# A change to a kernel

A Trainium2 kernel in raw Bass. Each change is traced through the code before it is run; then its result is given, and at the end why.

## The inputs

The reference program's inputs, by name, type and shape:

~~~text
x: float32 [16, 100, 256]
ctx_1024: float32 [16, 361, 256]
mask_Bx1x1xS2_ff1: float32 [16, 1, 1, 361]
L0_xattn_wq: float32 [256, 256]
L0_xattn_bq: float32 [256]
L0_xattn_wk: float32 [256, 256]
L0_xattn_bk: float32 [256]
L0_xattn_wv: float32 [256, 256]
L0_xattn_bv: float32 [256]
L0_xattn_wo: float32 [256, 256]
L0_xattn_bo: float32 [256]
L0_ffn_norm_g: float32 [256]
L0_ffn_norm_b: float32 [256]
L0_ffn_slot_g: float32 [256]
L0_ffn_slot_b: float32 [256]
L0_ffn_scale: float32 [1]
L0_ffn_slot_embeds: float32 [16, 64, 256]
L0_ffn_Wg: float32 [16, 256, 512]
L0_ffn_bg: float32 [16, 512]
L0_ffn_Wu: float32 [16, 256, 512]
L0_ffn_bu: float32 [16, 512]
L0_ffn_Wd: float32 [16, 512, 256]
L0_ffn_bd: float32 [16, 256]
~~~

## The kernel

This version passes the check below. Parts that the changes do not touch are left out, as marked.

~~~python
from contextlib import ExitStack
import concourse.bass as bass
from concourse import mybir
ALU = mybir.AluOpType
ACT = mybir.ActivationFunctionType
AX = mybir.AxisListType
F32 = mybir.dt.float32
F32R = mybir.dt.float32r
BF16 = mybir.dt.bfloat16
F16 = mybir.dt.float16
P = 128
BANK = 512
B, N, S, D = 16, 100, 361, 256
H = 16
HD = D // H
SCALE_INV = HD ** 0.5
MASK_ADD = 1e9
LN_EPS = 1e-5
E, SL, F = 16, 64, 512
PRODUCTS = [(0, 0), (1, 0), (0, 1), (1, 1), (2, 0), (0, 2)]
KQ_LOADS = 2 * len(PRODUCTS) + 1
ROWS_A = HD * len(PRODUCTS) + 3
ROWS_B = ROWS_A + 2
KC, NKC = 121, 3
KLAST = S - KC * (NKC - 1)
HH = H // 2
HB = HH // 2
NHALF = 2 * NKC
NB = 2 * NHALF
NG = H // 2
NBUF = 3
SLOTS = 14
AT = {
    "rows": 0, "max": 0, "maxT": 9, "max_parts": 9,
    "low": 2, "pv": 3,
    "v": (0, 1, 2), "v_hi": (2, 3), "v_res": (2, 3), "v_mid": (3, 4),
    "sum": 0, "att_n": 1, "att": 2, "attT": 4, "attT_out": 5, "y": 6, "x1": 6,
    "k": (5, 8), "k_out": (6, 9), "ln": 3, "xl": 5, "xlT": 7, "xlT_out": 8,
    "q": 9, "q_out": 10, "kq_hi": 11, "kq_res": 11, "kq_mid": 12,
}
OW = 3 * HD + 1
V_GROUPS = [(0, 2), (2, 3)]
def kc_size(j):
    return KC if j < NKC - 1 else KLAST
def at(ap, b):
    v = ap[bass.ds(b, 1)]
    names = " ".join("abcd"[:len(v.shape) - 1])
    return v.rearrange(f"o {names} -> (o {names.split()[0]}) {' '.join(names.split()[1:])}")
def at_mid(t, b):
    return t[:, bass.ds(b, 1), :].rearrange("p o d -> p (o d)")
def v_part(t, r, j0, j1, kn):
    return t[0:kn, j0:j1, :, r * HD:(r + 1) * HD]
def v_heads(t, j0, j1, kn):
    return t[0:kn, j0:j1, :].rearrange("p j (h d) -> p j h d", d=HD)
def v_ps_heads(t, kn):
    return t[0:kn].rearrange("p j (h d) -> p j h d", d=HD)
SC = E * SL // P
SG = SC // 2
BH = B // 2
ROWS = BH * SL
FC = F // P
def bg_col(t, pair, e, c):
    return t[:, 0, bass.ds(2 * pair + e, 1), c]
def bu_col(t, pair, e, c):
    return t[:, 1, bass.ds(2 * pair + e, 1), c]
def attention_phase(nc, ctx, a, keep):
    x, ctxT, mask = a["x"], a["ctxT"], a["mask"]
    x1_all, x_all = keep["x1"], keep["xn"]
    ident = keep["ident"]
    def sb(name, shape, dt):
        return ctx.enter_context(nc.sbuf_tensor(name, shape, dt))
    def sem(name):
        return ctx.enter_context(nc.semaphore(name))
    def banks(name):
        return [ctx.enter_context(nc.psum_tensor(f"{name}{i}", [P, BANK], F32)) for i in range(2)]
    proj, rows_ps, cols_ps, out_ps = banks("at_proj"), banks("at_rows"), banks("at_cols"), banks("at_out")
    k_ps = [t[:, 0:S] for t in proj]
    xlT_ps = proj[0][:, 0:2 * N].rearrange("p (c n) -> p c n", c=2)
    q_ps = proj[0][:, 2 * N:4 * N].rearrange("p (c n) -> p c n", c=2)
    attT_ps = proj[1][:, 0:2 * N].rearrange("p (c n) -> p c n", c=2)
    maxT_ps = rows_ps[0][0:H, S:S + N]
    y_ps = proj[1][0:N, D:2 * D]
    v_ps = [proj[0][:, :].rearrange("p (j d) -> p j d", j=2), proj[1][:, D:2 * D].rearrange("p (j d) -> p j d", j=1)]
    o_ps = [t[0:N, 0:HH * OW].rearrange("p (h w) -> p h w", h=HH) for t in out_ps]
    w = {n: sb(f"w_{n}", [P, 2, D], F32) for n in ("q", "k", "v", "o")}
    bq, bk = sb("bq", [P, 2], F32), sb("bk", [P, 2], F32)
    bv, bo = sb("bv", [N, D], F32), sb("bo", [N, D], F32)
    mask_in, mask_f, mask_r = sb("mask_in", [B, S], F32), sb("mask_f", [B, S], F32), sb("mask_r", [B, S], F32)
    mask_p = sb("mask_p", [B, 3, S], BF16)
    cx = [sb(f"cx{i}", [P, 2, S], F32) for i in range(NBUF)]
    stats, mv, rstd = sb("stats", [N, 6], F32), sb("mv", [N, 2], F32), sb("rstd", [N, 1], F32)
    var_eps, neg_half = sb("var_eps", [N, 1], F32), keep["neg_half"]
    xl, xlT = sb("xl", [N, D], F32), sb("xlT", [P, 2, N], F32)
    kq_f, kq_r = sb("kq_f", [P, 2, S + N], F32), sb("kq_r", [P, 2, S + N], F32)
    kq_p = sb("kq_p", [P, 2, 3, S + N], BF16)
    kq = [sb(f"kq{i}", [ROWS_B, H, S + N], BF16) for i in range(NBUF)]
    v_r = sb("v_r", [KC, NKC, D], F32)
    v3 = [sb(f"v3_{i}", [KC, NKC, H, OW], BF16) for i in range(NBUF)]
    head_max = sb("head_max", [N, H], F32)
    max_p = sb("max_p", [H, 2, N], BF16)
    p_f = [sb(f"p_f{i}", [KC, HH, N], F32) for i in range(NHALF)]
    p_h = [sb(f"p_h{i}", [KC, HH, N], F16) for i in range(NHALF)]
    p_l = [sb(f"p_l{i}", [KC, HH, N], F16) for i in range(NHALF)]
    o_sum, r_den = sb("o_sum", [N, H, HD], F32), sb("r_den", [N, H], F32)
    att_n, att = sb("att_n", [N, H, HD], F32), sb("att", [N, D], F32)
    attT = sb("attT", [P, 2, N], F32)
    kq_dram = [nc.dram_tensor(f"kq_parts{i}", [D, 3, S + N], BF16, kind="Internal").ap() for i in range(NBUF)]
    mask_dram = nc.dram_tensor("mask_parts", [B, 3, S], BF16, kind="Internal").ap()
    max_dram = [nc.dram_tensor(f"max_parts{i}", [2, H, N], BF16, kind="Internal").ap() for i in range(NBUF)]
    w_in = {n: sem(f"w{n}_in") for n in w}
    vec_in, mask_ld = sem("vec_in"), sem("mask_ld")
    mask_step, mask_done, mask_stored = sem("mask_step"), sem("mask_done"), sem("mask_stored")
    rows_set, ones_set = sem("rows_set"), sem("ones_set")
    ctx_in, x_in, base_ready = [sem(f"ctx_in{i}") for i in range(3)], [sem(f"x_in{i}") for i in range(2)], sem("base_ready")
    ln_stats, ln_mv, ln_var, ln_rstd, xl_ready = sem("ln_stats"), sem("ln_mv"), sem("ln_var"), sem("ln_rstd"), sem("xl_ready")
    xlT_done, xlT_ready, q_done, k_done, v_done = sem("xlT_done"), sem("xlT_ready"), sem("q_done"), sem("k_done"), sem("v_done")
    k_f_ready, q_f_ready = sem("k_f_ready"), sem("q_f_ready")
    kq_hi, kq_res, kq_mid, kq_lo = sem("kq_hi"), sem("kq_res"), sem("kq_mid"), sem("kq_lo")
    parts_stored, kq_in = sem("parts_stored"), [sem(f"kq_in{i}") for i in range(NBUF)]
    v_hi, v_res, v_mid, v_lo = sem("v_hi"), sem("v_res"), sem("v_mid"), sem("v_lo")
    s_done, max_ready, maxT_done, max_hi, max_lo = sem("s_done"), sem("max_ready"), sem("maxT_done"), sem("max_hi"), sem("max_lo")
    max_stored, maxrow_in = sem("max_stored"), sem("maxrow_in")
    st_done, p_f_ready, p_hi, p_lo_dve, p_lo_pool, pv_done = (
        sem("st_done"), sem("p_f_ready"), sem("p_hi"), sem("p_lo_dve"), sem("p_lo_pool"), sem("pv_done"))
    osum_ready, rden_ready, attn_ready, att_ready = sem("osum_ready"), sem("rden_ready"), sem("attn_ready"), sem("att_ready")
    attT_done, attT_ready, y_done, x1_ready = sem("attT_done"), sem("attT_ready"), sem("y_done"), sem("x1_ready")
    def steps(eng, step):
        for t in range(-3, 2):
            step(t, t, 0)
        trips = (B - 6) // NBUF
        with eng.Fori(0, trips) as trip:
            for i in range(NBUF):
                step(NBUF * trip + 2 + i, 2 + i, trip)
        for t in range(NBUF * trips + 2, B + 1):
            step(t, t, 0)
    def stages(t):
        return 0 <= t - 1 < B, 0 <= t < B, 0 <= t + 1 < B, 0 <= t + 2 < B, t + 3 < B
    pool_halves = (1, 4)
    dve_halves = [i for i in range(NHALF) if i not in pool_halves]
    def wait_p_lo(eng, b, i):
        if i in pool_halves:
            eng.wait_ge(p_lo_pool, b * len(pool_halves) + pool_halves.index(i) + 1)
        else:
            eng.wait_ge(p_lo_dve, b * len(dve_halves) + dve_halves.index(i) + 1)
    def low_part(eng, e, b, t, i, done):
        kn = kc_size(i // 2)
        e.wait_ge(p_f_ready, NB * b + 2 * i + 2)
        e.wait_ge(p_hi, NB * b + 2 * i + 2)
        if t >= 1:
            e.wait_ge(pv_done, NHALF * (b - 1) + i + 1)
        eng.tensor_tensor(p_l[i][0:kn], p_f[i][0:kn], p_h[i][0:kn], ALU.subtract).then_inc(done, 1)
    waited = keep["waited"]
    block = ctx.enter_context(nc.Block())
    @block.sync
    def _(sp):
        def load_w(n):
            sp.dma_start(w[n][:], a["w" + n].rearrange("(c p) n -> p c n", p=P)).then_inc(w_in[n], 16)
        def load_ctx(n, par, done=ctx_in[2]):
            sp.dma_start(cx[par][:], at(ctxT, n).rearrange("(c p) k -> p c k", p=P)).then_inc(done, 16)
# ... lines 160 to 177 left out
        def step(b, t, trip):
            out, weights, maxima, values, keys = stages(t)
            if maxima:
                m, i = b + 1, (t + 1) % NBUF
                sp.wait_ge(max_hi, m + 1)
# ... lines 183 to 190 left out
            if keys:
                p, i = b + 3, (t + 3) % NBUF
                if weights:
                    sp.wait_ge(st_done, NB * (b + 1))
                sp.dma_start(kq[i][3 * 32:ROWS_A, :, 0:S],
                             at(mask_dram, p).rearrange("r (o k) -> r o k", o=1).broadcast_to([3, H, S])
                             ).then_inc(kq_in[i], 16)
                sp.wait_ge(kq_hi, p + 1)
                sp.wait_ge(kq_mid, p + 1)
                sp.wait_ge(kq_lo, p + 1)
                sp.dma_start(kq_dram[i].rearrange("(c p) r k -> p c r k", p=P), kq_p[:]).then_inc(parts_stored, 16)
                sp.wait_ge(parts_stored, 16 * p + 16)
                by_head = kq_dram[i].rearrange("(h d) r k -> d h r k", d=HD)
                for n, (kp, qp) in enumerate(PRODUCTS):
                    rows = slice(HD * n, HD * n + HD)
                    sp.dma_start(kq[i][rows, :, 0:S], by_head[:, :, kp, 0:S]).then_inc(kq_in[i], 16)
                    sp.dma_start(kq[i][rows, :, S:S + N], by_head[:, :, qp, S:S + N]).then_inc(kq_in[i], 16)
        steps(sp, step)
    @block.gpsimd
    def _(pool):
        def residual(lo, hi):
            nc.gpsimd.tensor_tensor(x1_all[:, lo:hi], x_all[:, lo:hi], bo[:].rearrange("p (o d) -> p o d", o=1).broadcast_to([N, hi - lo, D]),
                                    ALU.add).then_inc(base_ready, 1)
        def step(b, t, trip):
            out, weights, maxima, values, keys = stages(t)
            p, n, m = b + 3, b + 2, b + 1
            if keys:
                pool.wait_ge(ln_mv, p + 1)
                if t >= -2:
                    pool.wait_ge(xl_ready, p)
                pool.sem_inc(waited, 1)
                nc.gpsimd.tensor_scalar(var_eps[:], mv[:, 1:2], LN_EPS, None, ALU.add).then_inc(ln_var, 1)
                pool.wait_ge(ln_var, p + 1)
                nc.gpsimd.tensor_tensor(rstd[:], var_eps[:], neg_half[0:N, :], ALU.pow).then_inc(ln_rstd, 1)
            if weights:
                low_part(nc.gpsimd, pool, b, t, pool_halves[0], p_lo_pool)
            if values:
                for g, (j0, j1) in enumerate(V_GROUPS):
                    kn = KC if j1 < NKC else KLAST
                    pool.wait_ge(v_res, 2 * n + g + 1)
                    pool.wait_ge(v_mid, 2 * n + g + 1)
                    nc.gpsimd.tensor_tensor(v_part(v3[(t + 2) % NBUF], 2, j0, j1, kn), v_heads(v_r, j0, j1, kn),
                                            v_part(v3[(t + 2) % NBUF], 1, j0, j1, kn), ALU.subtract).then_inc(v_lo, 1)
            if weights:
                low_part(nc.gpsimd, pool, b, t, pool_halves[1], p_lo_pool)
            if keys:
                pool.wait_ge(kq_res, p + 1)
                pool.wait_ge(kq_mid, p + 1)
                if t >= -2:
                    pool.wait_ge(parts_stored, 16 * p)
                nc.gpsimd.tensor_tensor(kq_p[:, :, 2, :], kq_r[:], kq_p[:, :, 1, :], ALU.subtract).then_inc(kq_lo, 1)
            if t == -3:
                pool.wait_ge(vec_in, 64)
                pool.wait_ge(x_in[0], 16)
                residual(0, 4)
            if t == -2:
                pool.wait_ge(x_in[1], 16)
                residual(4, B)
        steps(pool, step)
    @block.vector
    def _(dve):
        for i in range(NBUF):
            dve.memset(kq[i][3 * 32:ROWS_B, :, :], 1.0).then_inc(rows_set, 1)
            dve.memset(v3[i][:, :, :, 3 * HD:OW], 1.0).then_inc(ones_set, 1)
        dve.wait_ge(mask_ld, 16)
        nc.vector.tensor_scalar(mask_f[:], mask_in[:], -1.0, MASK_ADD * SCALE_INV, ALU.add, ALU.mult).then_inc(mask_step, 1)
        dve.wait_ge(mask_step, 1)
        nc.vector.tensor_copy(mask_p[:, 0, :], mask_f[:]).then_inc(mask_step, 1)
        dve.wait_ge(mask_step, 2)
        nc.vector.tensor_tensor(mask_r[:], mask_f[:], mask_p[:, 0, :], ALU.subtract).then_inc(mask_step, 1)
        dve.wait_ge(mask_step, 3)
        nc.vector.tensor_copy(mask_p[:, 1, :], mask_r[:]).then_inc(mask_step, 1)
        dve.wait_ge(mask_step, 4)
        nc.vector.tensor_tensor(mask_p[:, 2, :], mask_r[:], mask_p[:, 1, :], ALU.subtract).then_inc(mask_done, 1)
        def step(b, t, trip):
            out, weights, maxima, values, keys = stages(t)
            p, n, m = b + 3, b + 2, b + 1
            def head_maxima(h):
                dve.wait_ge(s_done, H * m + h + 1)
                if h == 0 and t >= 0:
                    dve.wait_ge(maxT_done, m)
                nc.vector.tensor_reduce(head_max[:, h:h + 1], rows_ps[h % 2][0:N, 0:S], AX.X, ALU.max).then_inc(max_ready, 1)
            def value_rest(g):
                j0, j1 = V_GROUPS[g]
                kn = KC if j1 < NKC else KLAST
                dve.wait_ge(v_hi, 2 * n + g + 1)
                if t >= -1:
                    dve.wait_ge(v_lo, 2 * n)
                nc.vector.tensor_tensor(v_heads(v_r, j0, j1, kn), v_ps_heads(v_ps[g], kn),
                                        v_part(v3[(t + 2) % NBUF], 0, j0, j1, kn), ALU.subtract).then_inc(v_res, 1)
            for s in range(SLOTS):
                if maxima and s - AT["max"] in range(NG):
                    head_maxima(2 * (s - AT["max"]))
                    head_maxima(2 * (s - AT["max"]) + 1)
                for i in dve_halves:
                    if weights and s == AT["low"] + 2 * i:
                        low_part(nc.vector, dve, b, t, i, p_lo_dve)
                if s == AT["ln"] and keys:
                    dve.wait_ge(x_in[0 if t < 1 else 1], 16)
                    if t >= -2:
                        dve.wait_ge(ln_rstd, p)
                    nc.vector.bn_stats(stats[:], at_mid(x_all, p)).then_inc(ln_stats, 1)
                    dve.wait_ge(ln_stats, p + 1)
                    dve.sem_inc(waited, 1)
                    nc.vector.bn_aggr(mv[:], stats[:]).then_inc(ln_mv, 1)
                if s == AT["xl"] and keys:
                    dve.wait_ge(ln_rstd, p + 1)
                    if t >= -2:
                        dve.wait_ge(xlT_done, p)
                    nc.vector.tensor_scalar(xl[:], at_mid(x_all, p), mv[:, 0:1], rstd[:], ALU.subtract, ALU.mult).then_inc(xl_ready, 1)
                if s == AT["sum"] and out:
                    dve.wait_ge(pv_done, NHALF * b)
                    if t >= 2:
                        dve.wait_ge(attn_ready, b - 1)
                    for g in range(2):
                        hs = slice(HH * g, HH * g + HH)
                        nc.vector.tensor_reduce(o_sum[:, hs, :], o_ps[g][:, :, 0:3 * HD].rearrange("p h (r d) -> p h d r", r=3),
                                                AX.X, ALU.add).then_inc(osum_ready, 1)
                        nc.vector.reciprocal(r_den[:, hs], o_ps[g][:, :, 3 * HD]).then_inc(rden_ready, 1)
                if s == AT["att_n"] and out:
                    dve.wait_ge(osum_ready, 2 * b)
                    dve.wait_ge(rden_ready, 2 * b)
                    if t >= 2:
                        dve.wait_ge(att_ready, b - 1)
                    nc.vector.tensor_tensor(att_n[:], o_sum[:], r_den[:].rearrange("p (h o) -> p h o", o=1).broadcast_to([N, H, HD]),
                                            ALU.mult).then_inc(attn_ready, 1)
                if s == AT["att"] and out:
                    dve.wait_ge(attn_ready, b)
                    dve.wait_ge(vec_in, 64)
                    if t >= 2:
                        dve.wait_ge(attT_done, b - 1)
                    nc.vector.tensor_tensor(att[:], att_n[:].rearrange("p h d -> p (h d)"), bv[:], ALU.add).then_inc(att_ready, 1)
                if s == AT["kq_res"] and keys:
                    dve.wait_ge(kq_hi, p + 1)
                    if t >= -2:
                        dve.wait_ge(kq_lo, p)
                    nc.vector.tensor_tensor(kq_r[:], kq_f[:], kq_p[:, :, 0, :], ALU.subtract).then_inc(kq_res, 1)
                if s == AT["x1"] and out:
                    dve.wait_ge(y_done, b)
                    dve.wait_ge(base_ready, 2)
                    nc.vector.tensor_tensor(at_mid(x1_all, b - 1), y_ps, at_mid(x1_all, b - 1), ALU.add).then_inc(x1_ready, 1)
                if s == AT["max_parts"] and maxima:
                    dve.wait_ge(maxT_done, m + 1)
                    if t >= 0:
                        dve.wait_ge(max_stored, 16 * m)
                    nc.vector.tensor_scalar(max_p[:, 0, :], maxT_ps, -1.0, None, ALU.mult).then_inc(max_hi, 1)
                    dve.wait_ge(max_hi, m + 1)
                    nc.vector.scalar_tensor_tensor(max_p[:, 1, :], maxT_ps, -1.0, max_p[:, 0, :], ALU.mult, ALU.subtract).then_inc(max_lo, 1)
                for g in range(2):
                    if s == AT["v_res"][g] and values:
                        value_rest(g)
        steps(dve, step)
    @block.scalar
    def _(act):
        act.dma_start(mask_in[:], mask).then_inc(mask_ld, 16)
        act.wait_ge(vec_in, 64)
        def step(b, t, trip):
            out, weights, maxima, values, keys = stages(t)
            p, n, m = b + 3, b + 2, b + 1
            def keys_out(c):
                act.wait_ge(k_done, 2 * p + c + 1)
                if t >= -2:
                    act.wait_ge(kq_res, p)
                nc.scalar.activation(kq_f[:, c, 0:S], k_ps[c], ACT.Identity, bias=bk[:, c:c + 1]).then_inc(k_f_ready, 1)
            def value_hi(g):
                j0, j1 = V_GROUPS[g]
                kn = KC if j1 < NKC else KLAST
                act.wait_ge(v_done, 2 * n + g + 1)
                if t >= 1:
                    act.wait_ge(pv_done, NHALF * b)
                nc.scalar.activation(v_part(v3[(t + 2) % NBUF], 0, j0, j1, kn), v_ps_heads(v_ps[g], kn), ACT.Copy).then_inc(v_hi, 1)
            def value_mid(g):
                j0, j1 = V_GROUPS[g]
                kn = KC if j1 < NKC else KLAST
                act.wait_ge(v_res, 2 * n + g + 1)
                nc.scalar.activation(v_part(v3[(t + 2) % NBUF], 1, j0, j1, kn), v_heads(v_r, j0, j1, kn), ACT.Copy).then_inc(v_mid, 1)
            for s in range(SLOTS):
                if weights and s < NB:
                    i, kn = s // 2, kc_size(s // 4)
                    src = cols_ps[s % 2][0:kn, 0:HB * N].rearrange("p (h n) -> p h n", n=N)
                    hs = slice(HB * (s % 2), HB * (s % 2) + HB)
                    act.wait_ge(st_done, NB * b + s + 1)
                    if t >= 1:
                        wait_p_lo(act, b - 1, i)
                        act.wait_ge(pv_done, NHALF * (b - 1) + i + 1)
                    nc.scalar.activation(p_f[i][0:kn, hs], src, ACT.Exp, scale=1.0 / SCALE_INV).then_inc(p_f_ready, 1)
                    nc.scalar.activation(p_h[i][0:kn, hs], src, ACT.Exp, scale=1.0 / SCALE_INV).then_inc(p_hi, 1)
                if keys:
                    if s in AT["k_out"]:
                        keys_out(AT["k_out"].index(s))
                    if s == AT["xlT_out"]:
                        act.wait_ge(xlT_done, p + 1)
                        if t >= -2:
                            act.wait_ge(q_done, p)
                        nc.scalar.activation(xlT[:], xlT_ps, ACT.Copy).then_inc(xlT_ready, 1)
                    if s == AT["q_out"]:
                        act.wait_ge(q_done, p + 1)
                        for c in range(2):
                            nc.scalar.activation(kq_f[:, c, S:S + N], q_ps[:, c, :], ACT.Identity, bias=bq[:, c:c + 1]).then_inc(q_f_ready, 1)
                    if s == AT["kq_hi"]:
                        act.wait_ge(k_f_ready, 2 * p + 2)
                        act.wait_ge(q_f_ready, 2 * p + 2)
                        if t >= -2:
                            act.wait_ge(parts_stored, 16 * p)
                        nc.scalar.activation(kq_p[:, :, 0, :], kq_f[:], ACT.Copy).then_inc(kq_hi, 1)
                    if s == AT["kq_mid"]:
                        act.wait_ge(kq_res, p + 1)
                        nc.scalar.activation(kq_p[:, :, 1, :], kq_r[:], ACT.Copy).then_inc(kq_mid, 1)
                if out and s == AT["attT_out"]:
                    act.wait_ge(attT_done, b)
                    if t >= 2:
                        act.wait_ge(y_done, b - 1)
                    nc.scalar.activation(attT[:], attT_ps, ACT.Copy).then_inc(attT_ready, 1)
                if values:
                    for g in range(2):
                        if s == AT["v_hi"][g]:
                            value_hi(g)
                        if s == AT["v_mid"][g]:
                            value_mid(g)
        steps(act, step)
    @block.tensor
    def _(pe):
        pe.wait_ge(keep["ident_set"], 2)
        pe.wait_ge(rows_set, NBUF)
        pe.wait_ge(ones_set, NBUF)
        def step(b, t, trip):
            out, weights, maxima, values, keys = stages(t)
            p, n, m = b + 3, b + 2, b + 1
            def scores(h):
                if h == 0:
                    turn = trip + (t + 1) // NBUF
                    pe.wait_ge(kq_in[(t + 1) % NBUF], 16 * KQ_LOADS * (turn + 1))
                    if t >= 0:
                        pe.wait_ge(max_lo, m)
                if h >= 2 or t >= 0:
                    pe.wait_ge(max_ready, H * m + h - 1)
                k = kq[(t + 1) % NBUF]
                nc.tensor.matmul(rows_ps[h % 2][0:N, 0:S], k[0:ROWS_A, h, S:S + N], k[0:ROWS_A, h, 0:S],
                                 start=True, stop=True).then_inc(s_done, 1)
            def scores_t(u):
                j, kn = u // 4, kc_size(u // 4)
                if u == 0:
                    pe.wait_ge(maxrow_in, 16 * (b + 1))
                if u >= 2 or t >= 1:
                    pe.wait_ge(p_f_ready, NB * b + u - 1)
                    pe.wait_ge(p_hi, NB * b + u - 1)
                for e in range(HB):
                    h = (u % 4) * HB + e
                    mm = nc.tensor.matmul(cols_ps[u % 2][0:kn, e * N:e * N + N], kq[t % NBUF][0:ROWS_B, h, j * KC:j * KC + kn],
                                          kq[t % NBUF][0:ROWS_B, h, S:S + N], start=True, stop=True)
                mm.then_inc(st_done, 1)
            def weighted(i):
                j, kn = i // 2, kc_size(i // 2)
                if i == 0:
                    pe.wait_ge(v_lo, 2 * b + 2)
                    pe.wait_ge(v_mid, 2 * b + 2)
                    if t >= 1:
                        pe.wait_ge(osum_ready, 2 * b)
                        pe.wait_ge(rden_ready, 2 * b)
                wait_p_lo(pe, b, i)
                for e in range(HH):
                    h = (i % 2) * HH + e
                    for part, pt in enumerate((p_h, p_l)):
                        mm = nc.tensor.matmul(o_ps[i % 2][:, e, :], pt[i][0:kn, e, :], v3[t % NBUF][0:kn, j, h, :],
                                              start=(j == 0 and e == 0 and part == 0), stop=(j == NKC - 1 and part == 1),
                                              skip_group_check=True)
                mm.then_inc(pv_done, 1)
            def keys_proj(c):
                if c == 0:
                    if t == -3:
                        pe.wait_ge(w_in["k"], 16)
                    if t < -1:
                        pe.wait_ge(ctx_in[t + 3], 16)
                    else:
                        pe.wait_ge(ctx_in[2], 16 * (p - 1))
                if c == 1 and out:
                    pe.wait_ge(x1_ready, b)
                elif values:
                    pe.wait_ge(v_hi, 2 * n + c + 1)
                    pe.wait_ge(v_res, 2 * n + c + 1)
                cx_p = cx[(t + 3) % NBUF]
                for kc in range(2):
                    mm = nc.tensor.matmul(k_ps[c], w["k"][:, kc, c * P:(c + 1) * P], cx_p[:, kc, :], start=(kc == 0), stop=(kc == 1))
                mm.then_inc(k_done, 1)
            def values_proj(j):
                g = 0 if j < V_GROUPS[0][1] else 1
                kn = kc_size(j)
                if j == 0:
                    if t == -2:
                        pe.wait_ge(w_in["v"], 16)
                    pe.wait_ge(q_f_ready, 2 * n + 2)
                if g == 1:
                    pe.wait_ge(k_f_ready, 2 * n + 2)
                cx_n = cx[(t + 2) % NBUF]
                for kc in range(2):
                    mm = nc.tensor.matmul(v_ps[g][0:kn, j - V_GROUPS[g][0], :], cx_n[:, kc, j * KC:j * KC + kn], w["v"][:, kc, :],
                                          start=(kc == 0), stop=(kc == 1))
                if j == V_GROUPS[g][1] - 1:
                    mm.then_inc(v_done, 1)
            if weights:
                scores_t(0)
                scores_t(1)
            for s in range(SLOTS):
                if maxima and s - AT["rows"] in range(NG):
                    scores(2 * (s - AT["rows"]))
                    scores(2 * (s - AT["rows"]) + 1)
                if weights and s + 2 < NB:
                    scores_t(s + 2)
                if keys:
                    if s in AT["k"]:
                        keys_proj(AT["k"].index(s))
                    if s == AT["xlT"]:
                        pe.wait_ge(xl_ready, p + 1)
                        pe.wait_ge(k_f_ready, 2 * p + 1)
                        for c in range(2):
                            mm = nc.tensor.transpose(xlT_ps[:, c, :], xl[:, c * P:(c + 1) * P], ident[0:N, 0:N])
                        mm.then_inc(xlT_done, 1)
                    if s == AT["q"]:
                        if t == -3:
                            pe.wait_ge(w_in["q"], 16)
                        pe.wait_ge(xlT_ready, p + 1)
                        for c in range(2):
                            for kc in range(2):
                                mm = nc.tensor.matmul(q_ps[:, c, :], w["q"][:, kc, c * P:(c + 1) * P], xlT[:, kc, :], start=(kc == 0), stop=(kc == 1))
                        mm.then_inc(q_done, 1)
                if out:
                    if s == AT["attT"]:
                        pe.wait_ge(att_ready, b)
                        if values:
                            pe.wait_ge(v_hi, 2 * n + 2)
                            pe.wait_ge(v_res, 2 * n + 2)
                        else:
                            pe.wait_ge(x1_ready, b - 1)
                        for c in range(2):
                            mm = nc.tensor.transpose(attT_ps[:, c, :], att[:, c * P:(c + 1) * P], ident[0:N, 0:N])
                        mm.then_inc(attT_done, 1)
                    if s == AT["y"]:
                        if t == 1:
                            pe.wait_ge(w_in["o"], 16)
                        pe.wait_ge(attT_ready, b)
                        for kc in range(2):
                            mm = nc.tensor.matmul(y_ps, attT[:, kc, :], w["o"][:, kc, :], start=(kc == 0), stop=(kc == 1))
                        mm.then_inc(y_done, 1)
                if values and s in AT["v"]:
                    values_proj(AT["v"].index(s))
                if maxima:
                    if s == AT["maxT"]:
                        pe.wait_ge(max_ready, H * (m + 1))
                        nc.tensor.transpose(maxT_ps, head_max[:], ident[0:N, 0:N]).then_inc(maxT_done, 1)
                if weights and s - AT["pv"] in range(0, 2 * NHALF, 2):
                    weighted((s - AT["pv"]) // 2)
        steps(pe, step)
def routing_phase(nc, ctx, a, keep):
    x1_all, xn_all, ident, neg_half = keep["x1"], keep["xn"], keep["ident"], keep["neg_half"]
    combine_dram, dispatch_dram = keep["combine_dram"], keep["dispatch_dram"]
    def sb(name, shape, dt):
        return ctx.enter_context(nc.sbuf_tensor(name, shape, dt))
    def sem(name):
        return ctx.enter_context(nc.semaphore(name))
    def psum(name, shape):
        return ctx.enter_context(nc.psum_tensor(name, shape, F32))
    bank_x = psum("rt_x", [P, BANK])
    logits = psum("rt_logits", [P, 2, BANK])
    slot_ps = psum("rt_slot", [P, 2, BANK])
    comb_ps = psum("rt_comb", [P, 2, BANK])
    xnT_ps = bank_x[:, 0:2 * N].rearrange("p (c n) -> p c n", c=2)
    seT_ps = bank_x[:, 0:2 * P].rearrange("p (c s) -> p c s", c=2)
    slot_in = [sb(f"slot_in{i}", [P, D], F32) for i in range(2)]
    slot_g, slot_b = sb("slot_g", [P, D], F32), sb("slot_b", [P, D], F32)
    norm_g, norm_b = sb("norm_g", [N, D], F32), sb("norm_b", [N, D], F32)
    scale = sb("scale", [P, 1], F32)
    st_s, mv_s, ve_s, rs_s = sb("st_s", [P, 6], F32), sb("mv_s", [P, 2], F32), sb("ve_s", [P, 1], F32), sb("rs_s", [P, 1], F32)
    se_n, se_g, se = sb("se_n", [P, D], F32), sb("se_g", [P, D], F32), sb("se", [P, D], F32)
    se_b = sb("se_b", [P, D], F32)
    seT = sb("seT", [P, 2, E * SL], F32)
    st, mv, ve, rs = sb("rt_st", [N, 6], F32), sb("rt_mv", [N, 2], F32), sb("rt_ve", [N, 1], F32), sb("rt_rs", [N, 1], F32)
    st2, mv2, ve2, rs2 = sb("rt_st2", [N, 6], F32), sb("rt_mv2", [N, 2], F32), sb("rt_ve2", [N, 1], F32), sb("rt_rs2", [N, 1], F32)
    y1, y2, y3, xn = (sb(f"rt_{n}", [N, D], F32) for n in ("y1", "y2", "y3", "xn"))
    xn_kept = sem("xn_kept")
    xnT = sb("rt_xnT", [P, 2, N], F32)
    neg_max, z_tok, rz_tok = sb("neg_max", [N, 1], F32), sb("z_tok", [N, 1], F32), sb("rz_tok", [N, 1], F32)
    e_comb, comb_n = sb("e_comb", [N, E * SL], F32), sb("comb_n", [N, E * SL], F32)
    l_sb = sb("l_sb", [N, E * SL], F32)
    neg_max_s, z_slot, rz_slot = sb("neg_max_s", [P, SC], F32), sb("z_slot", [P, SC], F32), sb("rz_slot", [P, SC], F32)
    e_disp, disp_n = sb("e_disp", [P, SC, N], F32), sb("disp_n", [P, SC, N], F32)
    combT = sb("combT", [P, SC, N], F32)
    dispT = sb("dispT", [N, E * SL], F32)
    par_in, slot_ld = sem("par_in"), [sem(f"slot_ld{i}") for i in range(2)]
    ss_stats, ss_mv, ss_ve, ss_rs, ss_n, ss_g, ss_b, ss_ready = (sem("ss_" + n) for n in
                                                                   ("stats", "mv", "ve", "rs", "n", "g", "b", "ready"))
    seT_done, seT_ready = sem("seT_done"), sem("seT_ready")
    l1_stats, l1_mv, l1_ve, l1_rs, l1_ready = (sem("l1_" + n) for n in ("stats", "mv", "ve", "rs", "ready"))
    l2_stats, l2_mv, l2_ve, l2_rs, l2_n, l2_g, xn_ready = (sem("l2_" + n) for n in ("stats", "mv", "ve", "rs", "n", "g", "ready"))
    xnT_done, xnT_ready, logits_done = sem("xnT_done"), sem("xnT_ready"), sem("logits_done")
    tokmax_ready, ecomb_ready, ztok_ready, lcopy_ready, rz_ready, combn_ready = (
        sem(n) for n in ("tokmax_ready", "ecomb_ready", "ztok_ready", "lcopy_ready", "rz_ready", "combn_ready"))
    lT_done, slotmax_ready, edisp_ready, rzs_ready, dispn_ready = (
        sem(n) for n in ("lT_done", "slotmax_ready", "edisp_ready", "rzs_ready", "dispn_ready"))
    combT_done, combT_ready, comb_stored = sem("combT_done"), sem("combT_ready"), sem("comb_stored")
    dispT_done, dispT_ready, disp_stored = sem("dispT_done"), sem("dispT_ready"), sem("disp_stored")
    def batches(eng, step):
        step(-1, False, False, True)
        step(0, False, True, True)
        with eng.Fori(1, B - 1) as b:
            step(b, True, True, True)
        step(B - 1, True, True, False)
    waited = keep["waited"]
    block = ctx.enter_context(nc.Block())
    @block.sync
    def _(sp):
        for t, n, rows in ((slot_g, "slot_g", P), (slot_b, "slot_b", P), (norm_g, "norm_g", N), (norm_b, "norm_b", N), (scale, "scale", P)):
            sp.dma_start(t[:], a[n].partition_broadcast(rows)).then_inc(par_in, 16)
        slots = a["slot_embeds"].rearrange("(j two) s d -> j (two s) d", two=2)
        for i in range(2):
            sp.dma_start(slot_in[i][:], slots[i]).then_inc(slot_ld[i], 16)
        with sp.Fori(0, SC // 2 - 1) as u:
            for i in range(2):
                sp.wait_ge(ss_n, 2 * u + i + 1)
                sp.sem_inc(waited, 1)
                sp.dma_start(slot_in[i][:], at(slots, 2 * u + i + 2)).then_inc(slot_ld[i], 16)
        def step(b, prev, cur, nxt):
            if cur:
                sp.wait_ge(combT_ready, 2 * b + 2)
                sp.dma_start(combine_dram[:, :, bass.ds(b, 1), :].rearrange("j p o n -> p j (o n)"), combT[:]).then_inc(comb_stored, 16)
                sp.wait_ge(dispT_ready, 2 * b + 2)
                sp.dma_start(dispatch_dram[:, :, bass.ds(b, 1), :].rearrange("j n o s -> n j (o s)"),
                             dispT[:].rearrange("n (j s) -> n j s", j=SC)).then_inc(disp_stored, 16)
        batches(sp, step)
        sp.wait_ge(comb_stored, 16 * B)
        sp.wait_ge(disp_stored, 16 * B)
    @block.gpsimd
    def _(pool):
        pool.wait_ge(par_in, 80)
        nc.gpsimd.tensor_tensor(se_b[:], slot_b[:], scale[:].broadcast_to([P, D]), ALU.mult).then_inc(ss_b, 1)
        def slot_rstd(j, first):
            pool.wait_ge(ss_mv, j + 1)
            pool.sem_inc(waited, 1)
            nc.gpsimd.tensor_scalar(ve_s[:], mv_s[:, 1:2], LN_EPS, None, ALU.add).then_inc(ss_ve, 1)
            pool.wait_ge(ss_ve, j + 1)
            if not first:
                pool.wait_ge(ss_n, j)
            nc.gpsimd.tensor_tensor(rs_s[:], ve_s[:], neg_half[:], ALU.pow).then_inc(ss_rs, 1)
# ... lines 633 to 654 left out
    def _(dve):
# ... lines 656 to 680 left out
        def step(b, prev, cur, nxt):
            n = b + 1
            if cur:
                dve.wait_ge(logits_done, b + 1)
                nc.vector.tensor_reduce(neg_max[:], logits[0:N, :, :].rearrange("p a b -> p (a b)"), AX.X, ALU.max, negate=True).then_inc(tokmax_ready, 1)
            if nxt:
                xb = at_mid(x1_all, n)
# ... lines 688 to 706 left out
            if cur:
                for g in range(2):
                    dve.wait_ge(lT_done, 2 * b + g + 1)
                    nc.vector.tensor_reduce(neg_max_s[:, SG * g:SG * g + SG], slot_ps[:, g, 0:SG * N].rearrange("p (j n) -> p j n", j=SG),
                                            AX.X, ALU.max, negate=True).then_inc(slotmax_ready, 1)
            if nxt:
                dve.wait_ge(l2_rs, n + 1)
# ... lines 714 to 780 left out
        def slot_transpose(j, first):
            pe.wait_ge(ss_ready, j + 1)
            if not first:
                pe.wait_ge(seT_ready, j)
            for c in range(2):
                mm = nc.tensor.transpose(seT_ps[:, c, :], se[:, c * P:(c + 1) * P], ident[:])
            mm.then_inc(seT_done, 1)
# ... lines 788 to 833 left out
def expert_phase(nc, ctx, a, keep, out):
    acc, xn_all = keep["x1"], keep["xn"]
    combine_dram, dispatch_dram = keep["combine_dram"], keep["dispatch_dram"]
    def sb(name, shape, dt):
        return ctx.enter_context(nc.sbuf_tensor(name, shape, dt))
    def sem(name):
        return ctx.enter_context(nc.semaphore(name))
    def psum(name, shape):
        return ctx.enter_context(nc.psum_tensor(name, shape, F32))
# ... lines 843 to 873 left out
    def pairs(eng, step):
        step(0, True, False)
        with eng.Fori(1, E // 2 - 1) as pair:
            step(pair, False, False)
        step(E // 2 - 1, False, True)
# ... lines 879 to 882 left out
        def step(pair, first, last):
            for h in range(2):
                for e in range(2):
                    u = 4 * pair + 2 * h + e
                    sp.wait_ge(eo_ready, 2 * u + 2)
                    sp.sem_inc(waited, 1)
                    if not first:
                        sp.wait_ge(comb_done, 4 * (2 * pair + h - 1))
                    dst = eo_pair[h][e * SL:(e + 1) * SL].rearrange("s (t two) d -> s t two d", two=2)
                    for odd in range(2):
                        sp.dma_start(dst[:, :, odd, :], eo[e][odd * SL:(odd + 1) * SL]).then_inc(eo_moved[h][e], 16)
# ... lines 894 to 899 left out
        def load_gate_up(e, pair):
            ex = 2 * pair + e
            pool.dma_start(wgu[e][:, :, 0, :], at(wg_d, ex)).then_inc(wgu_in[e], 16)
            pool.dma_start(wgu[e][:, :, 1, :], at(wu_d, ex)).then_inc(wgu_in[e], 16)
        def load_down(e, pair):
            ex = 2 * pair + e
            pool.dma_start(wd[e][:], at(wd_d, ex)).then_inc(wd_in[e], 16)
            pool.dma_start(bd[e][:], a["bd"][bass.ds(ex, 1), :].rearrange("o d -> (o d)").partition_broadcast(P)).then_inc(wd_in[e], 16)
# ... lines 908 to 934 left out
    def slots_round(r):
        return r // 2, range(4 * (r % 2), 4 * (r % 2) + 4)
# ... lines 937 to 939 left out
        def slots_lo(hs, h, r):
            m, bs = slots_round(r)
            dve.wait_ge(sh_ready, 4 * hs + r + 1)
            dst = slot_l[h][:, m, :, bs[0]:bs[-1] + 1, :].rearrange("p e b s -> p b e s")
            hi = slot_h[h][:, m, :, bs[0]:bs[-1] + 1, :].rearrange("p e b s -> p b e s").bitcast(F32)
            nc.vector.tensor_tensor(dst, mix_ps[r % 2][:, :].rearrange("p (b e s) -> p b e s", b=4, e=2), hi, ALU.subtract).then_inc(sl_ready, 1)
        def weights_lo(e, pair):
            dve.wait_ge(wh_ready[e], pair + 1)
            nc.vector.tensor_tensor(wgu_l[e][:], wgu[e][:], wgu_h[e][:].bitcast(F32), ALU.subtract).then_inc(wl_ready[e], 1)
        def combine_add(hs, h, r, start):
            dve.wait_ge(comb_done, 4 * hs + r + 1)
            if not (h == 0 and r == 0 and start):
                dve.wait_ge(acc_ready, 4 * hs + r)
            dst = acc[:, BH * h + 2 * r:BH * h + 2 * r + 2, :]
            nc.vector.tensor_tensor(dst, mix_ps[1 - r % 2][0:N, :].rearrange("p (b d) -> p b d", b=2), dst, ALU.add).then_inc(acc_ready, 1)
# ... lines 955 to 994 left out
        def slots_hi(hs, h, r, first):
            m, bs = slots_round(r)
            act.wait_ge(slots_done, 4 * hs + r + 1)
            if not first:
                act.wait_ge(up_done, FC * (2 * hs - 2))
            dst = slot_h[h][:, m, :, bs[0]:bs[-1] + 1, :].rearrange("p e b s -> p b e s")
            nc.scalar.activation(dst, mix_ps[r % 2][:, :].rearrange("p (b e s) -> p b e s", b=4, e=2), ACT.Copy).then_inc(sh_ready, 1)
        def weights_hi(e, pair):
            act.wait_ge(wgu_in[e], 32 * pair + 32)
            nc.scalar.activation(wgu_h[e][:], wgu[e][:], ACT.Copy).then_inc(wh_ready[e], 1)
# ... lines 1005 to 1028 left out
        def slots(hs, h, r):
            m, bs = slots_round(r)
            for i, j in enumerate(bs):
                b = BH * h + j
                mm = nc.tensor.matmul(mix_ps[r % 2][:, i * P:(i + 1) * P], xn_all[:, b, m * P:(m + 1) * P], disp[:, b, :], start=True, stop=True)
            mm.then_inc(slots_done, 1)
        def combine(hs, h, r):
            for i in range(2):
                j = 2 * r + i
                mm = nc.tensor.matmul(mix_ps[1 - r % 2][0:N, i * D:(i + 1) * D], comb[:, BH * h + j, :], eo_pair[h][:, j, :], start=True, stop=True)
            mm.then_inc(comb_done, 1)
# ... lines 1040 to 1102 left out
def build(nc, a, out):
    with ExitStack() as ctx:
        keep = {
            "x1": ctx.enter_context(nc.sbuf_tensor("x1", [N, B, D], F32)),
            "xn": ctx.enter_context(nc.sbuf_tensor("xn", [N, B, D], F32)),
            "ident": ctx.enter_context(nc.sbuf_tensor("ident", [P, P], F32)),
            "neg_half": ctx.enter_context(nc.sbuf_tensor("neg_half", [P, 1], F32)),
            "ident_set": ctx.enter_context(nc.semaphore("ident_set")),
            "waited": ctx.enter_context(nc.semaphore("waited")),
            "combine_dram": nc.dram_tensor("combine", [SC, P, B, N], F32, kind="Internal").ap(),
            "dispatch_dram": nc.dram_tensor("dispatch", [SC, N, B, P], F32, kind="Internal").ap(),
        }
        zero_set = ctx.enter_context(nc.semaphore("zero_set"))
        with nc.Block() as block:
            @block.gpsimd
            def _(pool):
                ident = keep["ident"]
                pool.memset(keep["neg_half"][:], -0.5).then_inc(keep["ident_set"], 1)
                pool.memset(ident[:], 0.0).then_inc(zero_set, 1)
                pool.wait_ge(zero_set, 1)
                pool.affine_select(out=ident[:], in_=ident[:], compare_op=ALU.not_equal, fill=1.0, base=0,
                                   pattern=[[-1, P]], channel_multiplier=1).then_inc(keep["ident_set"], 1)
# ... lines 1125 to 1129 left out
def kernel(**inputs):
# ... lines 1131 to 1133 left out
    def arr(name):
        return np.asarray(inputs[name])
# ... lines 1136 to 1149 left out
    a = {n[3:]: nc.dram_tensor(n, v.shape, mybir.dt.from_np(v.dtype), kind="ExternalInput").ap() for n, v in arrays.items()}
    out = nc.dram_tensor("out_x", (B, N, D), F32, kind="ExternalOutput").ap()
# ... lines 1152 to 1155 left out
~~~

## The check

Each version is built for the chip and then run in the instruction-level simulator with its race detector on. The run must end, and the outputs must be finite and agree with the reference within bounds. A version can fail by a data race, a semaphore race, a deadlock, NaN or inf, wrong values, a read of memory that it has not written, or a refusal by the build. The simulator fills memory that was never written with NaN and refuses most reads of bytes that still belong to an earlier tile. The race detector takes semaphore waits and drains, with what follows from them, as order. Queue order serves between TensorE's matmuls and transposes, except in the row-tile case below; on another engine it does not order a compute instruction's write after an earlier compute instruction's read, whatever the distance. It also counts as data races, when nothing orders them, two engines on one PSUM bank and 32-partition quadrant, reads included; two matmuls from different row tiles of one tiling mode into one bank and quadrant; and two Pool instructions in which different Q7 cores both read or both write the same 16 partitions, the cores being counted from each operand's start partition. A wait on an engine's compute instruction covers its earlier compute instructions. Most reads of SBUF or PSUM bytes last written under another tensor's name are refused, padding included.

## Change 1, to the kernel above

~~~diff
--- before.py
+++ after.py
@@ -29,14 +29,14 @@
 NB = 2 * NHALF
 NG = H // 2
 NBUF = 3
-SLOTS = 14
+SLOTS = 17
 AT = {
-    "rows": 0, "max": 0, "maxT": 9, "max_parts": 9,
-    "low": 2, "pv": 3,
-    "v": (0, 1, 2), "v_hi": (2, 3), "v_res": (2, 3), "v_mid": (3, 4),
-    "sum": 0, "att_n": 1, "att": 2, "attT": 4, "attT_out": 5, "y": 6, "x1": 6,
-    "k": (5, 8), "k_out": (6, 9), "ln": 3, "xl": 5, "xlT": 7, "xlT_out": 8,
-    "q": 9, "q_out": 10, "kq_hi": 11, "kq_res": 11, "kq_mid": 12,
+    "rows": 0, "max": 0, "heads": 3, "maxT": 6, "max_parts": 6,
+    "cols": 2, "exp": 2, "low": 4, "pv": 5,
+    "v": (0, 1, 1), "v_hi": (2, 2), "v_res": (3, 3), "v_mid": (4, 4),
+    "sum": 0, "att_n": 1, "att": 1, "attT": 4, "attT_out": 5, "y": 6, "x1": 7,
+    "k": (6, 8), "k_out": (7, 9), "ln": 3, "xl": 5, "xlT": 8, "xlT_out": 9,
+    "q": 10, "q_out": 11, "kq_hi": 12, "kq_res": 13, "kq_mid": 14,
 }
 OW = 3 * HD + 1
 V_GROUPS = [(0, 2), (2, 3)]
@@ -279,9 +279,9 @@
                 nc.vector.tensor_tensor(v_heads(v_r, j0, j1, kn), v_ps_heads(v_ps[g], kn),
                                         v_part(v3[(t + 2) % NBUF], 0, j0, j1, kn), ALU.subtract).then_inc(v_res, 1)
             for s in range(SLOTS):
-                if maxima and s - AT["max"] in range(NG):
-                    head_maxima(2 * (s - AT["max"]))
-                    head_maxima(2 * (s - AT["max"]) + 1)
+                for h in range(H):
+                    if maxima and s == AT["max"] + h // AT["heads"]:
+                        head_maxima(h)
                 for i in dve_halves:
                     if weights and s == AT["low"] + 2 * i:
                         low_part(nc.vector, dve, b, t, i, p_lo_dve)
@@ -365,11 +365,12 @@
                 act.wait_ge(v_res, 2 * n + g + 1)
                 nc.scalar.activation(v_part(v3[(t + 2) % NBUF], 1, j0, j1, kn), v_heads(v_r, j0, j1, kn), ACT.Copy).then_inc(v_mid, 1)
             for s in range(SLOTS):
-                if weights and s < NB:
-                    i, kn = s // 2, kc_size(s // 4)
-                    src = cols_ps[s % 2][0:kn, 0:HB * N].rearrange("p (h n) -> p h n", n=N)
-                    hs = slice(HB * (s % 2), HB * (s % 2) + HB)
-                    act.wait_ge(st_done, NB * b + s + 1)
+                u = s - AT["exp"]
+                if weights and u in range(NB):
+                    i, kn = u // 2, kc_size(u // 4)
+                    src = cols_ps[u % 2][0:kn, 0:HB * N].rearrange("p (h n) -> p h n", n=N)
+                    hs = slice(HB * (u % 2), HB * (u % 2) + HB)
+                    act.wait_ge(st_done, NB * b + u + 1)
                     if t >= 1:
                         wait_p_lo(act, b - 1, i)
                         act.wait_ge(pv_done, NHALF * (b - 1) + i + 1)
@@ -487,15 +488,12 @@
                                           start=(kc == 0), stop=(kc == 1))
                 if j == V_GROUPS[g][1] - 1:
                     mm.then_inc(v_done, 1)
-            if weights:
-                scores_t(0)
-                scores_t(1)
             for s in range(SLOTS):
-                if maxima and s - AT["rows"] in range(NG):
-                    scores(2 * (s - AT["rows"]))
-                    scores(2 * (s - AT["rows"]) + 1)
-                if weights and s + 2 < NB:
-                    scores_t(s + 2)
+                for h in range(H):
+                    if maxima and s == AT["rows"] + h // AT["heads"]:
+                        scores(h)
+                if weights and s - AT["cols"] in range(NB):
+                    scores_t(s - AT["cols"])
                 if keys:
                     if s in AT["k"]:
                         keys_proj(AT["k"].index(s))
~~~

### Trace

1. The diff in order.
 - Hunk 1: `SLOTS` goes from 14 to 17. `AT` gains `heads`, `cols` and `exp`, and almost every stage moves. The value stage becomes `"v": (0, 1, 1)`, with `v_hi` (2, 2), `v_res` (3, 3), `v_mid` (4, 4). The key stage becomes `k` (6, 8), `k_out` (7, 9). Buffers touched: PSUM `proj`, `rows_ps`, `cols_ps`, `out_ps`, and all their semaphores.
 - Hunk 2: the vector engine runs `head_maxima(h)` at slot `AT["max"] + h // 3`, on `rows_ps`, `head_max`, `max_ready`.
 - Hunk 3: the scalar engine runs exponentials with `u = s - AT["exp"]`, on `cols_ps`, `p_f`, `p_h`, `st_done`.
 - Hunk 4: the tensor engine drops the two early `scores_t` calls, issues `scores(h)` three to a slot, and runs `scores_t(s - 2)`.
 - No shape, tensor or semaphore is added, so space is unchanged.

2. Heads. With H = 16 and three per slot, heads 0..2 fall in slot 0, 3..5 in slot 1, and head 15 in slot 5. Each head appears once on each engine, in ascending order. `scores(h)` waits `max_ready >= H * m + h - 1`, so for m = 0, h = 14 it needs 13, given by head 12 in vector slot 4. In that slot `head_maxima` precedes `low_part`. Bank `rows_ps[h % 2]` is reused only after head h - 2 has been reduced. `maxT` at slot 6 waits `max_ready >= 16 * (m + 1)`, and the next `scores(0)` waits `max_lo >= m`. The reuse of the two banks stays ordered.

3. Transposed scores and exponentials. `scores_t(u)` runs at slots 2..13 for u = 0..11, and so do the exponentials. For u = 2, b = 0 the tensor engine waits `p_f_ready >= 1` and `p_hi >= 1`, so both reads of `cols_ps[0]` have ended. For u = 0 at t = 1 the waits are 12 - 1 = 11, which cover u = 10 of the batch before, the last user of bank 0. The removed calls took no wait with them, since every wait is inside `scores_t`.

4. Low parts and weighted sums. The vector halves are 0, 2, 3, 5, at slots 4, 8, 10, 14. Half i needs exponentials 2i and 2i + 1, at slots 2i + 2 and 2i + 3. `weighted(i)` comes at slot 5 + 2i, last at 15, below 17. `p_f` and `p_h` are rewritten only after `wait_p_lo` and `pv_done` for the prior batch. All six halves fit in the loop.

5. Could the output stage now wait in a circle? `sum` 0, `att_n` 1 and `att` 1 appear in that order in the slot body. The tensor engine transposes at slot 4, scalar copies at 5, `y` follows at 6, `x1` at vector slot 7. `keys_proj(1)` at slot 8 waits `x1_ready >= b`, whose producer has by then all its inputs. The stage itself makes no circle.

6. Key stage. The two entries of `k` (6, 8) are distinct, so `AT["k"].index(s)` gives 0 at slot 6 and 1 at slot 8. In step t = -3, p = 0 and only `keys` is true. `keys_proj(0)`, `keys_proj(1)`, `xlT` at 8 and `q` at 10 are issued, and scalar gives `k_f_ready` 2 and `q_f_ready` 2 before `kq_hi`. Vector `kq_res` at 13 follows, then `kq_mid` at 14. Step -3 finishes.

7. Value stage: is every j of `values_proj` still issued? The tensor engine has `if values and s in AT["v"]:` followed by `values_proj(AT["v"].index(s))`, unchanged. In the old tuple (0, 1, 2) all entries differ. In (0, 1, 1):
 - slot 0: index 0, `values_proj(0)`;
 - slot 1: `index(1)` returns the first match, 1, so `values_proj(1)`;
 - slot 2: 2 is not in the tuple, so nothing.
 `values_proj(2)` is never issued. The scalar and vector engines loop `for g in range(2)` and compare each entry, so their equal entries do run both groups.

8. What depends on j = 2? `V_GROUPS = [(0, 2), (2, 3)]`. The increment is under `if j == V_GROUPS[g][1] - 1`, so j = 1 gives one for group 0 and j = 2 would give one for group 1. With j = 2 missing, each step adds 1 to `v_done` rather than 2.

9. Step t = -2 by hand, n = 0, p = 1, with `values` and `keys` true, `maxima`, `weights`, `out` false.
 - Tensor slot 0: `q_f_ready >= 2` holds. Slot 1: `v_done` becomes 1.
 - Scalar slot 2: `value_hi(0)` waits `v_done >= 1`, passes, `v_hi` = 1. `value_hi(1)` waits `v_done >= 2` and holds the scalar queue.
 - Vector slot 3: `value_rest(0)` gives `v_res` = 1. `value_rest(1)` waits `v_hi >= 2` and stops.
 - Tensor slot 6: `keys_proj(0)` waits `v_hi >= 1` and `v_res >= 1`, passes. Slot 8: `keys_proj(1)` takes the `elif values` arm and waits `v_hi >= 2`.

10. Could the next step's increment free it? `v_done` 2 would come from `values_proj(1)` of t = -1, but the tensor engine is held at slot 8 of t = -2 by `v_hi >= 2`, which only the held scalar engine can give. The circle is closed. Pool at t = -2 waits on `v_res >= 2` or `xl_ready`, and sync on `kq_hi >= 2`; neither increments `v_done`.

11. Might a race or unwritten read come earlier? `stats` is rewritten after `ln_rstd >= 1`, which follows `bn_aggr`. The write of `proj[0]` by `values_proj(0)` follows both `q_f_ready` increments, and `keys_proj(0)` follows the scalar and vector reads of group 0. The `v_ps[1]` that `values_proj(2)` leaves unwritten is not read by `value_hi(1)` or `value_rest(1)`, because both are held. Nothing earlier appears in the printed lines; the omitted sync lines load data and do not raise `v_done` in any printed form.

12. Weighing: the rescheduling of heads, exponentials and weighted sums closes on its waits. The duplicate slot in `AT["v"]` loses the third value projection on every schedule, so the forecast is a stop in step t = -2, with scalar waiting on `v_done`, and vector and tensor waiting on `v_hi`.

Verdict before the run: it deadlocks (chance of passing: 2 in 100).

### Result

The version deadlocked.

~~~text
DeadlockException: Deadlock detected!
simulate(): machine quiescent with 10 timeline(s) still parked — deadlock:
  Core 0: ACT waits for PE, PE waits for ACT.
  The program has branches, so an instruction said to be still to come may never run.
  Core 0: ACT is stuck at I-1921 (Activation, kernel.py:361): v_done (Sem129) is 1 and must be >= 2. PE I-3064 (Matmult, kernel.py:487) would add 1, but comes 19 instructions after I-3037, where PE is stuck; 8 more instructions would add to it.
  Core 0: PE is stuck at I-3037 (EventSemaphore, just before kernel.py:474): v_hi (Sem140) is 1 and must be >= 2. ACT I-1921 (Activation, kernel.py:361) would add 1, but ACT is stuck at it; 18 more instructions would add to it.
  Core 0: PL is stuck at I-452 (TensorTensor, kernel.py:232): v_mid (Sem142) is 0 and must be >= 1. ACT I-1923 (Activation, kernel.py:366) would add 1, but comes 1 instruction after I-1921, where ACT is stuck; 19 more instructions would add to it.
  Core 0: SP is stuck at I-111 (EventSemaphore, just before kernel.py:201): kq_hi (Sem132) is 1 and must be >= 2. ACT I-1941 (Activation, kernel.py:396) would add 1, but comes 12 instructions after I-1921, where ACT is stuck; 8 more instructions 
~~~

## Trying a fix

Steps 7 to 9 found it: ACT I-1921 is `value_hi(1)`, with `v_done` 1 against 2, and PE I-3037 is the `v_hi` wait of `keys_proj(1)`. The repair must issue `values_proj(2)`; a lookup by j does so and keeps the tuple (0, 1, 1).

~~~diff
--- before.py
+++ after.py
@@ -530,6 +530,7 @@
                             mm = nc.tensor.matmul(y_ps, attT[:, kc, :], w["o"][:, kc, :], start=(kc == 0), stop=(kc == 1))
                         mm.then_inc(y_done, 1)
-                if values and s in AT["v"]:
-                    values_proj(AT["v"].index(s))
+                for j in range(NKC):
+                    if values and s == AT["v"][j]:
+                        values_proj(j)
                 if maxima:
                     if s == AT["maxT"]:
~~~

Each value step now issues j = 0, 1, 2 and adds 2 to `v_done`, so `value_hi(1)` and then `keys_proj(1)` are freed. `values_proj(2)` in slot 1 waits for `k_f_ready` of the step before, and where that step has `out`, `keys_proj(1)` there already followed `x1_ready` (before that, `y_ps` has not been used), so `proj[1]` is free. The risk is a fault in the later steps, which the stop at t = -2 hid; the printed waits show none, but some sync lines are left out. Chance of passing: 90 in 100.

The patched version passed the check.

The run confirms that the third projection was all that was missing: the patched version passed, though it was not run on a chip. The patch cures the fault and gives up nothing of the change, since slots (0, 1, 1) stay. The forecast guessed that left-out sync lines held no second fault; the pass bears that out for the simulator. Setting the third entry of `AT["v"]` back to 2 would issue the third projection too, one slot later; that version was not run.

## Why change 1 failed

The deciding rule is Python's, not the chip's: `tuple.index` returns the first match, so a table with a repeated slot issues one call where two are due. Before the change the entries (0, 1, 2) were distinct, and that alone protected the lookup.

A chip would be harmed too, because the waits cannot be met; the Trainium skill's page on debugging hangs names unsatisfiable semaphore waits as a usual cause. Not run on a chip.

The trace in hindsight. Steps 7 to 9 decided it and hold. Step 10 is false where it says Pool "waits on `v_res >= 2` or `xl_ready`": Pool has passed `v_res >= 1` and stops at `v_mid >= 1` in group 0, because `value_mid(0)` is queued behind the held `value_hi(1)`. Step 11 leaned on left-out sync lines for `v_done`; the message settles that doubt: it counts one PE matmul and 8 more instructions that would add, and the remaining value steps of the tensor engine's stream give exactly these nine (t = -1 to 1, three in the loop body, t = 11 to 13). Step 1 overstates where it says that almost every stage moves: `rows`, `max`, `sum`, `att_n`, `attT`, `attT_out`, `y`, `ln` and `xl` keep their slots. The failing run stops at t = -2 and so does not test what steps 2 to 5 say of heads, exponentials and weighted sums; the patched version keeps that schedule and passed.

To carry over. When a schedule table gets two entries in one slot, check every lookup of the form `s in T` with `T.index(s)`: it issues only the first of them, so count the calls and the increments that each step still makes.
